# A change to a kernel

A Trainium2 kernel in raw Bass. Each change is traced through the code before it is run; then its result is given, and at the end why.

## The inputs

From the reference program:

~~~python
kernel_name = 'mk_conv_seq_d2_conv_nchw512_3912d8'
~~~

The reference program's inputs, by name, type and shape:

~~~text
x: float32 [8, 512, 32, 32]
L0_conv_Wq: float32 [512, 512]
L0_conv_bq: float32 [512]
L0_conv_Wk: float32 [512, 512]
L0_conv_bk: float32 [512]
L0_conv_Wv: float32 [512, 512]
L0_conv_bv: float32 [512]
L0_conv_Wo: float32 [512, 512]
L0_conv_bo: float32 [512]
L0_conv_Wsp: float32 [8, 512]
L0_conv_bsp: float32 [8]
L0_conv_Wse1: float32 [32, 512]
L0_conv_bse1: float32 [32]
L0_conv_Wse2: float32 [512, 32]
L0_conv_bse2: float32 [512]
L0_conv_gamma: float32 [512]
L0_conv_beta: float32 [512]
L1_conv_PE: float32 [32, 32, 32]
L1_conv_Wq: float32 [256, 512]
L1_conv_bq: float32 [256]
L1_conv_Wk: float32 [256, 512]
L1_conv_bk: float32 [256]
L1_conv_Wv: float32 [512, 512]
L1_conv_bv: float32 [512]
L1_conv_W1: float32 [512, 512]
L1_conv_b1: float32 [512]
L1_conv_W2: float32 [512, 512]
L1_conv_b2: float32 [512]
~~~

## The kernel

This version passes the check below. Parts that the changes do not touch are left out, as marked.

~~~python
from contextlib import ExitStack
import concourse.bass as bass
from concourse import mybir
F32 = mybir.dt.float32
F32R = mybir.dt.float32r
ALU = mybir.AluOpType
ACT = mybir.ActivationFunctionType
AX_X = mybir.AxisListType.X
P = 128
B, C, H, W = 8, 512, 32, 32
N = H * W
HALF = 512
NH = N // HALF
CC = C // P
HEADS = 8
PAIRS = HEADS // 2
D = C // HEADS
NT = N // P
TILES = 2 * NT
GT = TILES // NH
SE = C // 16
G = 7
# ... lines 23 to 25 left out
DQ = 32
QS1 = 2 * DQ
SCALE0 = D ** -0.5
SCALE1 = 1.0 / float(DQ) ** 0.5
FIRST = 0
MISH_TOP = 20.0
V0 = {name: i * CC for i, name in enumerate(["bq", "bk", "bv", "bo", "bse2", "gamma", "beta"])}
# ... lines 33 to 35 left out
def spread(n):
    cell = [i * G // n for i in range(n)]
    return [(cell.index(g), n - cell[::-1].index(g)) for g in range(G)]
def layer0(nc, x, w_qkv, w_out, vec, w_sp, b_sp, w_se1, b_se1, w_se2, ident_d, mask_d, y):
    with ExitStack() as ctx:
        def sb(name, shape, dt=F32):
            return ctx.enter_context(nc.sbuf_tensor(name, shape, dt))
        def ps(name, shape):
            return ctx.enter_context(nc.psum_tensor(name, shape, F32))
        def sem(name):
            return ctx.enter_context(nc.semaphore(name))
        ident = sb("ident0", [P, P])
# ... lines 48 to 61 stand in the diff
        yt = sb("yt", [P, CC, N])
        rstd = sb("rstd", [P, N])
        gate = sb("gate", [HEADS, N])
        rows = sb("rows", [HEADS, G, W])
        cells = sb("cells", [HEADS, G, G])
        wide = sb("wide", [HEADS, G, W])
        mrow = sb("mrow", [HEADS, 3, N])
        pooled = sb("pooled", [P, CC])
# ... lines 70 to 78 stand in the diff
        k2 = [sb(f"k2_{j}", [D + 4, N], F32R) for j in range(2)]
        vt = sb("vt0", [P, NT, P])
        prob = sb("prob", [P, 2, N])
        pt = sb("pt", [P, 2, NT, HALF])
        nmax = sb("nmax0", [P, TILES])
        zsum = sb("zsum0", [P, TILES])
        zinv = sb("zinv0", [P, TILES])
        zrow = sb("zrow", [P, HALF])
# ... lines 87 to 97 stand in the diff
        y_out = sem("y_out")
        sp_ps = sem("sp_ps")
        sp_e = sem("sp_e")
        mask_ok = sem("mask_ok")
        pool_ok = sem("pool_ok")
# ... lines 103 to 112 stand in the diff
        exp_ok = sem("exp_ok")
        t_ps = sem("t_ps")
        pt_a, pt_d = sem("pt_a"), sem("pt_d")
        zinv_ok = sem("zinv_ok")
        o_ps = sem("o_ps")
        zrow_ok = sem("zrow_ok")
# ... lines 119 to 125 left out
        dchain = sem("dchain0")
        COPIES = 6 * 16
        def vec_at(name, c):
# ... lines 129 to 134 stand in the diff
                for dst, src in ((ident, ident_d), (wo, w_out), (vecs, vec), (wsp, w_sp), (bsp[:, 0:1], b_sp),
# ... lines 136 to 142 stand in the diff
                    sp.dma_start(mask_d[:, 0:3, :], mrow[:]).then_inc(mask_out, 16)
                    sp.dma_start(mask_d[:, 3:4, :], mrow[:, 2:3, :]).then_inc(mask_out, 16)
# ... lines 145 to 204 stand in the diff
                    for g in range(NH):
# ... lines 206 to 228 stand in the diff
                            pe.matmul(halves(ps_s[j], g), q1[j][:, t * P:(t + 1) * P], halves(k1[j], g),
                                      start=True, stop=False)
                            mm = pe.matmul(halves(ps_s[j], g), q2[j][:, t * P:(t + 1) * P], halves(k2[j], g),
                                           start=False, stop=True)
                        mm.then_inc(s_ps, 1)
                    def turn(i):
                        pe.wait_ge(exp_ok, it * TILES + i + 1)
                        for h, copied in ((0, pt_a), (1, pt_d)):
                            if i:
                                pe.wait_ge(copied, it * TILES + i)
                            for m in range(4 * h, 4 * h + 4):
                                mm = pe.transpose(ps_t[:, m * P:(m + 1) * P], prob[:, i % 2, m * P:(m + 1) * P],
# ... lines 241 to 304 stand in the diff
                                      lambda c: attn[:, c, :], wo_ps)
# ... lines 306 to 325 stand in the diff
                    act.activation(sez[:], sez[:], ACT.Exp, scale=-1.0).then_inc(see_ok, 1)
                def gated(k):
                    act.wait_ge(cw_ok, k + 1)
# ... lines 329 to 346 stand in the diff
                            act.wait_ge(t_ps, (it * TILES + i) * 2 - 2)
                        act.activation(prob[:, i % 2, :], ps_s[i % 2][:], ACT.Exp, bias=nmax[:, i:i + 1],
                                       accum_out=zsum[:, i:i + 1]).then_inc(exp_ok, 1)
                    def copy_t(i):
                        act.wait_ge(t_ps, (it * TILES + i) * 2 + 1)
                        q = i // 2 % 4
                        act.activation(pt[:, i % 2, 0:4, q * P:(q + 1) * P],
                                       ps_t[:, 0:HALF].rearrange("p (m n) -> p m n", m=4),
                                       ACT.Identity).then_inc(pt_a, 1)
                    def copy_z(g):
# ... lines 357 to 396 stand in the diff
                        act.wait_ge(nrm_ok, b * CC + c + 1)
                        act.activation(yt[:, c, :], yt[:, c, :], ACT.Identity, bias=vec_at("beta", c),
                                       scale=vec_at("gamma", c)).then_inc(res_ok, 1)
                    for c in range(CC):
                        act.wait_ge(res_ok, b * CC + c + 1)
                        act.dma_start(y[bass.ds(b, 1), :, c, :].rearrange("o p n -> (o p) n"),
                                      yt[:, c, :]).then_inc(y_out, 16)
            @block.vector
            def _(dve):
                ch = [0]
                STEPS = 8
                def link(ins, k):
# ... lines 409 to 426 stand in the diff
                    for i, (lo, hi) in enumerate(bins(H)):
                        last = dve.tensor_reduce(rows[:, i, :], pixels[:, :, lo:hi], AX_X, ALU.add)
                    link(last, k)
                    for first in (0, 1):
                        n = bins(H)[first][1] - bins(H)[first][0]
                        last = dve.tensor_scalar(rows[:, first::2, :], rows[:, first::2, :], 1.0 / n, None, ALU.mult)
                    link(last, k)
                    for i, (lo, hi) in enumerate(bins(W)):
                        last = dve.tensor_reduce(cells[:, :, i:i + 1], rows[:, :, lo:hi], AX_X, ALU.add)
                    link(last, k)
                    for first in (0, 1):
                        n = bins(W)[first][1] - bins(W)[first][0]
                        last = dve.tensor_scalar(cells[:, :, first::2], cells[:, :, first::2], 1.0 / n, 0.5,
                                                 ALU.mult, ALU.is_gt)
                    link(last, k)
                    for lo, hi, i in ((*s, i) for i, s in enumerate(spread(W))):
                        last = dve.tensor_copy(wide[:, :, lo:hi], cells[:, :, i:i + 1].broadcast_to([HEADS, G, hi - lo]))
                    link(last, k)
                    for r, (scale, bias) in enumerate(((-NEG_HI, NEG_HI), (-NEG_LO, NEG_LO), (1.0, 0.0))):
                        grid = mrow[:, r, :].rearrange("p (h w) -> p h w", h=H)
                        for i, (lo, hi) in enumerate(spread(H)):
                            last = dve.tensor_scalar(grid[:, lo:hi, :],
# ... lines 449 to 469 stand in the diff
                                          negate=True).then_inc(max_ok, 1)
                    def copy_t(i):
                        q = i // 2 % 4
                        dve.wait_ge(t_ps, (it * TILES + i) * 2 + 2)
                        dve.tensor_copy(pt[:, i % 2, 4:8, q * P:(q + 1) * P],
# ... lines 475 to 518 stand in the diff
                        dve.wait_ge(wo_ps, b * CC + c + 1)
                        if c == 0:
                            dve.wait_ge(y_out, b * CC * 16 + 1)
                        dve.scalar_tensor_tensor(yt[:, c, :], ps_s[c % 2][:], vec_at("bo", c), xf[:, c, :],
                                                 ALU.add, ALU.add).then_inc(y_ok, 1)
# ... lines 524 to 537 stand in the diff
            return ctx.enter_context(nc.sbuf_tensor(name, shape, dt))
        def ps(name, shape):
            return ctx.enter_context(nc.psum_tensor(name, shape, F32))
        def sem(name):
            return ctx.enter_context(nc.semaphore(name))
        w1 = sb("w1", [P, CC, C])
        w2 = sb("w2", [P, CC, C])
        vecs = sb("vecs1", [P, len(V1) * CC])
        bv = sb("bv1", [P, C])
        pos = sb("pos", [P, N])
        wpair = [sb(f"wpair1_{u}", [P, CC, 2 * P]) for u in range(2)]
        xin = sb("xin", [P, CC, N])
        full = sb("full1", [P, N])
        high = sb("high1", [P, N], F32R)
        low = sb("low1", [P, N], F32R)
        ks = [[sb(f"ks{u}_{j}", [P, N], F32R) for j in range(2)] for u in range(2)]
        qs = [[sb(f"qs{u}_{j}", [P, N], F32R) for j in range(2)] for u in range(2)]
        vt = [sb(f"vt1_{u}", [P, NT, P]) for u in range(2)]
        vs = sb("vs", [P, 2, 2, D])
        prob = sb("prob1", [P, 2, 2, N])
        attn = sb("attn1", [P, CC, N])
        hid = sb("hid1", [P, CC, N])
# ... lines 560 to 565 left out
        nmax = sb("nmax1", [P, TILES])
        nms = sb("nms", [P, TILES])
        zsum = sb("zsum1", [P, TILES])
        zinv = sb("zinv1", [P, TILES])
        ps_s = [ps(f"ps1_s{i}", [P, N]) for i in range(2)]
        ps_o = ps("ps1_o", [P, N])
        ps_p = ps("ps1_p", [P, N])
        const_in = sem("const1_in")
        x_in = sem("x1_in")
        r_in = sem("r1_in")
        w_in = [sem("w1_in0"), sem("w1_in1")]
        op_in = sem("op_in")
        out_done = sem("out_done")
        qk_ps = sem("qk1_ps")
        v_ps = sem("v1_ps")
        full_ok, high_ok, low_ok = sem("full1_ok"), sem("high1_ok"), sem("low1_ok")
        v_ok = sem("v1_ok")
        s_ps = sem("s1_ps")
        max_ok = sem("max1_ok")
        nms_ok = sem("nms_ok")
        exp_ok = sem("exp1_ok")
        zinv_ok = sem("zinv1_ok")
# ... lines 588 to 600 left out
        def halves(t, g):
            return t[:, g * HALF:(g + 1) * HALF]
        with nc.Block() as block:
            @block.sync
            def _(sp):
                for dst, src in ((w1, w1_d), (w2, w2_d), (vecs, vec), (pos, pe_d)):
                    sp.dma_start(dst[:], src).then_inc(const_in, 16)
                sp.dma_start(bv[:], bv_d.partition_broadcast(P)).then_inc(const_in, 16)
                for u in range(2):
                    sp.dma_start(wpair[u][:], w_qkv[u]).then_inc(w_in[u], 16)
                sp.dma_start(xin[:], y[0]).then_inc(x_in, 16)
                def operands(k, u):
                    sp.wait_ge(low_ok, k + 1)
                    for j in range(2):
                        q = slice(DQ * j, DQ * j + DQ)
                        kk = slice(QS1 + DQ * j, QS1 + DQ * j + DQ)
                        for quad, (q_part, k_part) in enumerate(((high, high), (high, low), (low, high), (low, low))):
                            own = slice(quad * DQ, quad * DQ + DQ)
                            sp.dma_start(qs[u][j][own, :].bitcast(F32), q_part[q, :].bitcast(F32)).then_inc(op_in, 16)
                            sp.dma_start(ks[u][j][own, :].bitcast(F32), k_part[kk, :].bitcast(F32)).then_inc(op_in, 16)
                def weights(k, u):
                    sp.wait_ge(v_ps, k + 1)
                    sp.dma_start(wpair[u % 2][:], w_qkv[(u + 2) % PAIRS]).then_inc(w_in[u % 2], 16)
                operands(0, 0)
                weights(0, 0)
                sp.sem_inc(out_done, 1)
                with sp.Fori(0, B) as b:
                    nxt = sp.snap((b + 1) % B)
                    for u in range(PAIRS):
                        k = sp.snap(b * PAIRS + u + 1)
                        operands(k, (u + 1) % 2)
                        if u == 0:
                            sp.wait_ge(out_done, b * CC * 16 + 1)
                            sp.dma_start(res[:], y[bass.ds(b, 1)].rearrange("o p c n -> (o p) c n")).then_inc(r_in, 16)
                        weights(k, (u + 1) % PAIRS)
                        if u == PAIRS - 2:
                            sp.dma_start(xin[:], y[bass.ds(nxt, 1)].rearrange("o p c n -> (o p) c n")).then_inc(x_in, 16)
                    for c in range(CC):
                        sp.wait_ge(res_ok, b * CC + c + 2)
                        sp.dma_start(out[bass.ds(b, 1), c * P:(c + 1) * P, :].rearrange("o p n -> (o p) n"),
                                     res[:, c, :]).then_inc(out_done, 16)
                sp.wait_ge(out_done, B * CC * 16 + 1)
                sp.wait_ge(x_in, (B + 1) * 16)
                for u in range(2):
                    sp.wait_ge(w_in[u], (B * PAIRS // 2 + 1 + (u == 0)) * 16)
                sp.wait_ge(op_in, (B * PAIRS + 1) * MOVES)
            @block.tensor
            def _(pe):
                def chunk_product(dst, w, src, done):
                    for g in range(NH):
                        for c in range(CC):
                            mm = pe.matmul(halves(dst, g), w(c), halves(src(c), g), start=c == 0, stop=c == CC - 1)
                    mm.then_inc(done, 1)
                def qk_quarter(k, u, n):
# ... lines 655 to 658 left out
                    if n == 3:
                        mm.then_inc(qk_ps, 1)
                def v_tiles(k, u, tiles):
# ... lines 662 to 665 left out
                    if m == NT - 1:
                        mm.then_inc(v_ps, 1)
                def scores(it, u, t):
                    for j in range(2):
                        pe.wait_ge(exp_ok, it * TILES + 2 * t + j + 1)
                        for g in range(NH):
                            mm = pe.matmul(halves(ps_s[j], g), ks[u % 2][j][:, t * P:(t + 1) * P],
                                           halves(qs[u % 2][j], g), start=True, stop=True)
                        mm.then_inc(s_ps, 1)
# ... lines 675 to 743 left out
                def exps(it, t):
                    for j in range(2):
                        i = 2 * t + j
                        act.wait_ge(nms_ok, it * TILES + i + 1)
                        act.wait_ge(o_ps, it * NT + t + 1)
                        act.activation(prob[:, t % 2, j, :], ps_s[j][:], ACT.Exp, bias=nms[:, i:i + 1],
                                       scale=SCALE1, accum_out=zsum[:, i:i + 1]).then_inc(exp_ok, 1)
# ... lines 751 to 790 left out
                def pair_values(k, u):
                    dve.wait_ge(v_ps, k + 1)
                    dve.tensor_tensor(vt[u % 2][:], ps_p[:].rearrange("p (m n) -> p m n", m=NT),
                                      bv[:, u * P:(u + 1) * P].rearrange("p (o n) -> p o n", o=1)
                                      .broadcast_to([P, NT, P]), ALU.add).then_inc(v_ok, 1)
                def maxima(it, t):
                    for j in range(2):
                        i = 2 * t + j
                        dve.wait_ge(s_ps, it * TILES + i + 1)
                        dve.tensor_reduce(nmax[:, i:i + 1], ps_s[j][:], AX_X, ALU.max,
                                          negate=True).then_inc(max_ok, 1)
                        dve.wait_ge(max_ok, it * TILES + i + 1)
                        dve.tensor_scalar(nms[:, i:i + 1], nmax[:, i:i + 1], SCALE1, None,
                                          ALU.mult).then_inc(nms_ok, 1)
# ... lines 805 to 902 left out
~~~

## The check

Each version is built for the chip and then run in the instruction-level simulator with its race detector on. The run must end, and the outputs must be finite and agree with the reference within bounds. A version can fail by a data race, a semaphore race, a deadlock, NaN or inf, wrong values, a read of memory that it has not written, or a refusal by the build. The simulator fills memory that was never written with NaN and refuses most reads of bytes that still belong to an earlier tile.

## Change 1, to the kernel above

~~~diff
--- before.py
+++ after.py
@@ -48,14 +48,15 @@
         mean_w = sb("mean_w", [P, P])
         wo = sb("wo", [P, CC, C])
         vecs = sb("vecs0", [P, len(V0) * CC])
-        bq8 = sb("bq8", [P, CC])
+        bias = sb("bias", [P, 2])
         eps = sb("eps", [P, 1])
         wsp = sb("wsp", [P, CC, HEADS])
         bsp = sb("bsp", [HEADS, 2])
         wse1 = sb("wse1", [P, CC, SE])
         bse1 = sb("bse1", [SE, 1])
         wse2 = sb("wse2", [SE, C])
-        wpair = sb("wpair0", [P, CC, 3 * P])
+        wqk = sb("wqk", [P, CC, 2 * P])
+        wv = sb("wv", [P, CC, P])
         xraw = sb("xraw", [P, CC, N])
         xf = sb("xf", [P, CC, N])
         attn = sb("attn0", [P, CC, N])
@@ -70,9 +71,9 @@
         hid = sb("hid", [SE, 1])
         sez = sb("sez", [P, CC])
         cw = sb("cw", [P, CC])
-        full = sb("full", [P, N])
-        high = sb("high", [P, N], F32R)
-        low = sb("low", [P, N], F32R)
+        full = sb("full", [P, HALF])
+        high = [sb(f"qk_high{o}", [P, N], F32R) for o in range(2)]
+        low = [sb(f"qk_low{o}", [P, N], F32R) for o in range(2)]
         q1 = [sb(f"q1_{j}", [P, N], F32R) for j in range(2)]
         k1 = [sb(f"k1_{j}", [P, N], F32R) for j in range(2)]
         q2 = [sb(f"q2_{j}", [D + 4, N], F32R) for j in range(2)]
@@ -87,11 +88,11 @@
         ps_s = [ps(f"ps_s{i}", [P, N]) for i in range(2)]
         ps_t = ps("ps_t", [P, N])
         ps_o = ps("ps_o", [P, HALF])
-        ps_z = ps("ps_z", [P, HALF])
+        ps_p = ps("ps_p", [P, HALF])
         const_in = sem("const_in")
         const_ok = sem("const_ok")
         x_in = sem("x_in")
-        w_in = sem("w_in")
+        wqk_in, wv_in = sem("wqk_in"), sem("wv_in")
         mask_out = sem("mask_out")
         mask_in = sem("mask_in")
         q_in, k_in = sem("q_in"), sem("k_in")
@@ -103,10 +104,12 @@
         se1_ps, hid_ok, se2_ps, sez_ok, see_ok = (sem(n) for n in ("se1_ps", "hid_ok", "se2_ps", "sez_ok", "see_ok"))
         cw_ok = sem("cw_ok")
         xf_ok = sem("xf_ok")
-        q_ps, k_ps, v_ps = sem("q_ps"), sem("k_ps"), sem("v_ps")
+        qk_ps = sem("qk_ps")
         full_ok = sem("full_ok")
         high_ok = sem("high_ok")
         low_ok = sem("low_ok")
+        bias_ok = sem("bias_ok")
+        v_ps = sem("v_ps")
         v_ok = sem("v_ok")
         s_ps = sem("s_ps")
         max_ok = sem("max_ok")
@@ -129,6 +132,14 @@
             return vecs[:, V0[name] + c:V0[name] + c + 1]
         def halves(t, g):
             return t[:, g * HALF:(g + 1) * HALF]
+        V_AT = (0, 1)
+        QK_AT = {i: [] for i in range(TILES)}
+        for n in range(4 * CC):
+            QK_AT[2 + n // 2 if n < 4 else n].append((n // CC, n % CC))
+        SP_AT = {i: QK_AT[i] for i in range(GT)}
+        POOL_AT = {2 * c + 2: c for c in range(CC)}
+        SQUEEZE_AT, EXCITE_AT, GATE_AT = 10, 12, 13
+        ENDS = {i: n for i in range(TILES) for n, c in QK_AT[i] if c == CC - 1}
         with nc.Block() as block:
             @block.sync
             def _(sp):
@@ -136,7 +147,12 @@
                                  (wse1, w_se1), (bse1, b_se1), (wse2, w_se2)):
                     sp.dma_start(dst[:] if dst is not bsp else dst, src).then_inc(const_in, 16)
                 sp.dma_start(xraw[:], x[0]).then_inc(x_in, 16)
-                sp.dma_start(wpair[:], w_qkv[0]).then_inc(w_in, 16)
+                def load_qk(pair):
+                    sp.dma_start(wqk[:], w_qkv[pair, :, :, 0:2 * P].rearrange("o p c n -> (o p) c n")).then_inc(wqk_in, 16)
+                def load_v(pair):
+                    sp.dma_start(wv[:], w_qkv[pair, :, :, 2 * P:].rearrange("o p c n -> (o p) c n")).then_inc(wv_in, 16)
+                load_qk(slice(0, 1))
+                load_v(slice(0, 1))
                 sp.wait_ge(const_ok, 1)
                 def gates(k, nxt):
                     sp.wait_ge(mask_ok, k + 1)
@@ -145,60 +161,68 @@
                     sp.wait_ge(xf_ok, k + 1)
                     sp.dma_start(xraw[:], x[nxt].rearrange("o p c n -> (o p) c n")).then_inc(x_in, 16)
                     sp.wait_ge(mask_out, (k + 1) * 32)
-                def project(k, p, nxt):
-                    sp.wait_ge(low_ok, k * 2 + 1)
+                def operands(k, p, own_pair, nxt):
+                    if k is not FIRST:
+                        sp.wait_ge(v_ps, k * 2)
+                        load_v(own_pair)
+                        sp.wait_ge(s_ps, k * TILES)
+                    sp.wait_ge(low_ok, k * 4 + 2)
                     for j in range(2):
                         own = slice(D * j, D * j + D)
-                        sp.dma_start(q1[j][0:D, :].bitcast(F32), high[own, :].bitcast(F32)).then_inc(q_in, 16)
-                        sp.dma_start(q1[j][D:P, :].bitcast(F32), low[own, :].bitcast(F32)).then_inc(q_in, 16)
-                        sp.dma_start(q2[j][0:D, :].bitcast(F32), high[own, :].bitcast(F32)).then_inc(q_in, 16)
+                        sp.dma_start(q1[j][0:D, :].bitcast(F32), high[0][own, :].bitcast(F32)).then_inc(q_in, 16)
+                        sp.dma_start(q1[j][D:P, :].bitcast(F32), low[0][own, :].bitcast(F32)).then_inc(q_in, 16)
+                        sp.dma_start(q2[j][0:D, :].bitcast(F32), high[0][own, :].bitcast(F32)).then_inc(q_in, 16)
                     for j in range(2):
                         one = mask_d[bass.ds(p * 2 + j, 1)].rearrange("o r n -> (o r) n")
                         sp.dma_start(q2[j][D:D + 2, :].bitcast(F32), one[0:2, :]).then_inc(mask_in, 16)
                         sp.dma_start(k2[j][D:D + 2, :].bitcast(F32), one[2:4, :]).then_inc(mask_in, 16)
                         sp.dma_start(k2[j][D + 2:D + 4, :].bitcast(F32), one[0:2, :]).then_inc(mask_in, 16)
-                    sp.wait_ge(low_ok, k * 2 + 2)
+                    sp.wait_ge(low_ok, k * 4 + 4)
                     for j in range(2):
                         own = slice(D * j, D * j + D)
-                        sp.dma_start(k1[j][0:D, :].bitcast(F32), high[own, :].bitcast(F32)).then_inc(k_in, 16)
-                        sp.dma_start(k1[j][D:P, :].bitcast(F32), high[own, :].bitcast(F32)).then_inc(k_in, 16)
-                        sp.dma_start(k2[j][0:D, :].bitcast(F32), low[own, :].bitcast(F32)).then_inc(k_in, 16)
-                    sp.wait_ge(v_ps, k + 1)
-                    sp.dma_start(wpair[:], w_qkv[nxt].rearrange("o p c n -> (o p) c n")).then_inc(w_in, 16)
+                        sp.dma_start(k1[j][0:D, :].bitcast(F32), high[1][own, :].bitcast(F32)).then_inc(k_in, 16)
+                        sp.dma_start(k1[j][D:P, :].bitcast(F32), high[1][own, :].bitcast(F32)).then_inc(k_in, 16)
+                        sp.dma_start(k2[j][0:D, :].bitcast(F32), low[1][own, :].bitcast(F32)).then_inc(k_in, 16)
+                    load_qk(nxt)
                 gates(0, slice(1, 2))
-                project(0, 0, slice(1, 2))
+                operands(0, 0, None, slice(1, 2))
                 with sp.Fori(0, B) as b:
                     ahead = sp.snap((b + 2) % B)
                     with sp.Fori(0, PAIRS - 1) as p:
                         nxt = sp.snap((p + 2) % PAIRS)
-                        project(sp.snap(b * PAIRS + p + 1), p + 1, bass.ds(nxt, 1))
+                        operands(sp.snap(b * PAIRS + p + 1), p + 1, bass.ds(p + 1, 1), bass.ds(nxt, 1))
                     gates(sp.snap(b + 1), bass.ds(ahead, 1))
-                    project(sp.snap(b * PAIRS + PAIRS), 0, slice(1, 2))
+                    operands(sp.snap(b * PAIRS + PAIRS), 0, slice(0, 1), slice(1, 2))
                 sp.wait_ge(y_out, B * CC * 16 + 1)
                 sp.wait_ge(x_in, (B + 2) * 16)
-                sp.wait_ge(w_in, (B * PAIRS + 2) * 16)
+                sp.wait_ge(wqk_in, (B * PAIRS + 2) * 16)
+                sp.wait_ge(wv_in, (B * PAIRS + 1) * 16)
                 sp.wait_ge(mask_in, (B * PAIRS + 1) * COPIES)
                 sp.wait_ge(q_in, (B * PAIRS + 1) * COPIES)
                 sp.wait_ge(k_in, (B * PAIRS + 1) * COPIES)
             @block.tensor
             def _(pe):
-                def spatial(k):
-                    pe.wait_ge(x_in, (k + 1) * 16)
-                    for g in range(NH):
-                        for c in range(CC):
-                            mm = pe.matmul(halves(ps_s[0][0:HEADS], g), wsp[:, c, :], halves(xraw[:, c, :], g),
-                                           start=c == 0, stop=c == CC - 1)
-                    mm.then_inc(sp_ps, 1)
+                def spatial(k, g, c):
+                    if c == 0:
+                        if g:
+                            pe.wait_ge(sp_e, k * 2 + 1)
+                        elif k is not FIRST:
+                            pe.wait_ge(v_ok, (k * PAIRS) * 2)
+                        pe.wait_ge(x_in, (k + 1) * 16)
+                    mm = pe.matmul(ps_p[0:HEADS, :], wsp[:, c, :], halves(xraw[:, c, :], g),
+                                   start=c == 0, stop=c == CC - 1)
+                    if c == CC - 1:
+                        mm.then_inc(sp_ps, 1)
                 def squeeze(k):
-                    pe.wait_ge(pool_ok, k + 1)
-                    for c in range(CC):
-                        mm = pe.matmul(ps_s[1][0:SE, 0:1], wse1[:, c, :], pooled[:, c:c + 1],
+                    pe.wait_ge(pool_ok, (k + 1) * CC)
+                    for c in range(CC):
+                        mm = pe.matmul(ps_p[0:SE, 0:1], wse1[:, c, :], pooled[:, c:c + 1],
                                        start=c == 0, stop=c == CC - 1)
                     mm.then_inc(se1_ps, 1)
                 def excite(k):
                     pe.wait_ge(hid_ok, k + 1)
                     for c in range(CC):
-                        mm = pe.matmul(ps_s[1][:, HALF + c:HALF + c + 1], wse2[:, c * P:(c + 1) * P], hid[:],
+                        mm = pe.matmul(ps_p[:, 1 + c:2 + c], wse2[:, c * P:(c + 1) * P], hid[:],
                                        start=True, stop=True)
                     mm.then_inc(se2_ps, 1)
                 def chunk_product(dst, w, src, done):
@@ -206,23 +230,31 @@
                         for c in range(CC):
                             mm = pe.matmul(halves(dst, g), w(c), halves(src(c), g), start=c == 0, stop=c == CC - 1)
                     mm.then_inc(done, 1)
-                def queries(k):
-                    pe.wait_ge(w_in, (k + 1) * 16)
-                    chunk_product(ps_s[0], lambda c: wpair[:, c, 0:P], lambda c: xf[:, c, :], q_ps)
-                def keys(k):
-                    chunk_product(ps_s[1], lambda c: wpair[:, c, P:2 * P], lambda c: xf[:, c, :], k_ps)
-                def pair_values(k):
-                    pe.wait_ge(full_ok, k * 2 + 1)
-                    for m in range(NT):
+                def quarter(k, n, c, dst):
+                    if n == 0 and c == 0:
+                        pe.wait_ge(wqk_in, (k + 1) * 16)
+                    mm = pe.matmul(dst, wqk[:, c, n // NH * P:(n // NH + 1) * P], halves(xf[:, c, :], n % NH),
+                                   start=c == 0, stop=c == CC - 1)
+                    if c == CC - 1:
+                        mm.then_inc(qk_ps, 1)
+                def queries_keys(k):
+                    for n in range(4):
                         for c in range(CC):
-                            mm = pe.matmul(ps_s[0][:, m * P:(m + 1) * P], xf[:, c, m * P:(m + 1) * P],
-                                           wpair[:, c, 2 * P:3 * P], start=c == 0, stop=c == CC - 1)
-                    mm.then_inc(v_ps, 1)
-                def attend(it, first, rest):
+                            quarter(k, n, c, halves(ps_s[n // NH], n % NH))
+                def attend(it, last):
+                    def values(g):
+                        if g:
+                            pe.wait_ge(v_ok, it * 2 + 1)
+                        else:
+                            pe.wait_ge(wv_in, (it + 1) * 16)
+                            pe.wait_ge(zrow_ok, it * NH + 1)
+                        for m in range(4):
+                            for c in range(CC):
+                                mm = pe.matmul(ps_p[:, m * P:(m + 1) * P], xf[:, c, (4 * g + m) * P:(4 * g + m + 1) * P],
+                                               wv[:, c, :], start=c == 0, stop=c == CC - 1)
+                        mm.then_inc(v_ps, 1)
                     def scores(i):
                         j, t = i % 2, i // 2
-                        if i == 0:
-                            pe.wait_ge(v_ok, it + 1)
                         if i >= 2:
                             pe.wait_ge(exp_ok, it * TILES + i - 1)
                         for g in range(NH):
@@ -241,64 +273,84 @@
                                                   ident[:])
                             mm.then_inc(t_ps, 1)
                     def weigh(g):
-                        last = GT * g + GT - 1
-                        pe.wait_ge(pt_a, it * TILES + last + 1)
-                        pe.wait_ge(pt_d, it * TILES + last + 1)
+                        end = GT * g + GT - 1
+                        pe.wait_ge(pt_a, it * TILES + end + 1)
+                        pe.wait_ge(pt_d, it * TILES + end + 1)
                         if g:
                             pe.wait_ge(at_ok, it * NH + g)
+                        else:
+                            pe.wait_ge(v_ok, it * 2 + 2)
                         for m in range(NT):
                             for j in range(2):
                                 own = slice(D * j, D * j + D)
                                 pe.matmul(ps_o[own, :], vt[:, m, own], pt[:, j, m, :],
                                           start=m == 0, stop=m == NT - 1)
-                        pe.wait_ge(zinv_ok, it * TILES + last + 1)
+                        pe.wait_ge(zinv_ok, it * TILES + end + 1)
+                        if last:
+                            pe.wait_ge(*((sez_ok, b + 2) if g else (sp_e, b * 2 + 4)))
+                        else:
+                            pe.wait_ge(full_ok, (it + 1) * 4 + 2 * g + 2)
                         for t in range(GT // 2):
                             for j in range(2):
                                 i = GT * g + 2 * t + j
-                                mm = pe.matmul(ps_z[D * j:D * j + D, t * P:(t + 1) * P],
+                                mm = pe.matmul(ps_p[D * j:D * j + D, t * P:(t + 1) * P],
                                                zinv[:, i:i + 1].broadcast_to([P, D]), ident[:],
                                                start=True, stop=True)
                         mm.then_inc(o_ps, 1)
+                    def filler(i):
+                        if i in V_AT:
+                            values(V_AT.index(i))
+                        elif last:
+                            if i in SP_AT:
+                                for n, c in SP_AT[i]:
+                                    spatial(b + 1, n, c)
+                            if i == SQUEEZE_AT:
+                                pe.wait_ge(zrow_ok, it * NH + 2)
+                                squeeze(b + 1)
+                            if i == EXCITE_AT:
+                                excite(b + 1)
+                        else:
+                            for n, c in QK_AT[i]:
+                                if c == 0 and n == 0:
+                                    pe.wait_ge(v_ok, it * 2 + 2)
+                                elif c == 0 and n == 2:
+                                    pe.wait_ge(zrow_ok, it * NH + 2)
+                                elif c == 0:
+                                    pe.wait_ge(full_ok, (it + 1) * 4 + n)
+                                quarter(it + 1, n, c, ps_p[:])
                     pe.wait_ge(q_in, (it + 1) * COPIES)
+                    pe.wait_ge(mask_in, (it + 1) * COPIES)
                     pe.wait_ge(k_in, (it + 1) * COPIES)
-                    pe.wait_ge(mask_in, (it + 1) * COPIES)
                     scores(0)
-                    scores(1)
-                    for i in range(TILES - 1):
-                        if i >= 1 and i != GT:
+                    for i in range(TILES):
+                        if i < TILES - 1 and i != GT:
                             scores(i + 1)
+                        if i != GT:
+                            filler(i)
                         turn(i)
+                        if i == GT:
+                            filler(i)
                         if i == GT - 1:
                             scores(i + 2)
                             weigh(0)
-                    pe.wait_ge(exp_ok, it * TILES + TILES - 1)
-                    first()
-                    turn(TILES - 1)
-                    rest()
                     weigh(1)
                 pe.wait_ge(const_in, 8 * 16)
                 pe.wait_ge(const_ok, 1)
-                spatial(0)
+                for g in range(NH):
+                    for c in range(CC):
+                        spatial(FIRST, g, c)
+                pe.wait_ge(sp_e, 2)
                 squeeze(0)
                 excite(0)
                 pe.wait_ge(xf_ok, 1)
-                pe.wait_ge(sp_e, 1)
-                queries(0)
-                keys(0)
-                pair_values(0)
+                queries_keys(0)
                 with pe.Fori(0, B) as b:
                     with pe.Fori(0, PAIRS - 1) as p:
-                        it = pe.snap(b * PAIRS + p)
-                        attend(it, lambda: queries(it + 1), lambda: keys(it + 1))
-                        pair_values(it + 1)
+                        attend(pe.snap(b * PAIRS + p), False)
                     it = pe.snap(b * PAIRS + PAIRS - 1)
-                    attend(it, lambda: spatial(b + 1), lambda: squeeze(b + 1))
-                    excite(b + 1)
-                    pe.wait_ge(sp_e, b + 2)
+                    attend(it, True)
                     pe.wait_ge(at_ok, (b + 1) * NH * PAIRS)
                     for o in range(CC):
-                        if o == 1:
-                            pe.wait_ge(sez_ok, b + 2)
                         if o >= 2:
                             pe.wait_ge(y_ok, b * CC + o - 1)
                         chunk_product(ps_s[o % 2], lambda c: wo[:, c, o * P:(o + 1) * P],
@@ -306,20 +358,18 @@
                     pe.wait_ge(y_ok, (b + 1) * CC)
                     chunk_product(ps_t, lambda c: mean_w[:], lambda c: yt[:, c, :], mean_ps)
                     pe.wait_ge(xf_ok, b + 2)
-                    queries(it + 1)
-                    keys(it + 1)
+                    queries_keys(it + 1)
                     pe.wait_ge(sq_ok, (b + 1) * CC)
                     chunk_product(ps_t, lambda c: mean_w[:], lambda c: attn[:, c, :], var_ps)
-                    pair_values(it + 1)
             @block.scalar
             def _(act):
-                def spatial(k):
-                    act.wait_ge(sp_ps, k + 1)
-                    act.activation(gate[:], ps_s[0][0:HEADS, :], ACT.Exp, bias=bsp[:, 1:2],
+                def spatial(k, g):
+                    act.wait_ge(sp_ps, k * 2 + g + 1)
+                    act.activation(halves(gate, g), ps_p[0:HEADS, :], ACT.Exp, bias=bsp[:, 1:2],
                                    scale=-1.0).then_inc(sp_e, 1)
                 def squeeze(k):
                     act.wait_ge(se1_ps, k + 1)
-                    act.activation(hid[:], ps_s[1][0:SE, 0:1], ACT.Relu, bias=bse1[:],
+                    act.activation(hid[:], ps_p[0:SE, 0:1], ACT.Relu, bias=bse1[:],
                                    scale=1.0 / N).then_inc(hid_ok, 1)
                 def excite(k):
                     act.wait_ge(sez_ok, k + 1)
@@ -329,18 +379,28 @@
                     for c in range(CC):
                         last = act.activation(xf[:, c, :], xraw[:, c, :], ACT.Identity, scale=cw[:, c:c + 1])
                     last.then_inc(xf_ok, 1)
-                def queries(k, p):
-                    act.wait_ge(q_ps, k + 1)
-                    if k is not FIRST:
-                        act.wait_ge(low_ok, k * 2)
-                    act.activation(full[:], ps_s[0][:], ACT.Identity, bias=bq8[:, bass.ds(p, 1)],
-                                   scale=SCALE0).then_inc(full_ok, 1)
-                def keys(k, p):
-                    act.wait_ge(k_ps, k + 1)
-                    act.wait_ge(low_ok, k * 2 + 1)
-                    act.activation(full[:], ps_s[1][:], ACT.Identity,
-                                   bias=vecs[:, bass.ds(p + V0["bk"], 1)]).then_inc(full_ok, 1)
-                def attend(it, steps):
+                def biases(p):
+                    act.activation(bias[:, 0:1], vecs[:, bass.ds(p + V0["bq"], 1)], ACT.Identity, scale=SCALE0)
+                    act.activation(bias[:, 1:2], vecs[:, bass.ds(p + V0["bk"], 1)], ACT.Identity).then_inc(bias_ok, 1)
+                def quarter(k, n, src):
+                    if n == 0:
+                        act.wait_ge(bias_ok, k + 1)
+                    act.wait_ge(qk_ps, k * 4 + n + 1)
+                    if n or k is not FIRST:
+                        act.wait_ge(low_ok, k * 4 + n)
+                    if n < NH:
+                        ins = act.activation(full[:], src, ACT.Identity, bias=bias[:, 0:1], scale=SCALE0)
+                    else:
+                        ins = act.activation(full[:], src, ACT.Identity, bias=bias[:, 1:2])
+                    ins.then_inc(full_ok, 1)
+                def queries_keys(k):
+                    for n in range(4):
+                        quarter(k, n, halves(ps_s[n // NH], n % NH))
+                def attend(it, p, last):
+                    def values(g):
+                        act.wait_ge(v_ps, it * 2 + g + 1)
+                        act.activation(vt[:, 4 * g:4 * g + 4, :], ps_p[:].rearrange("p (m n) -> p m n", m=4),
+                                       ACT.Identity).then_inc(v_ok, 1)
                     def exps(i):
                         act.wait_ge(max_ok, it * TILES + i + 1)
                         if i >= 2:
@@ -357,40 +417,48 @@
                         act.wait_ge(o_ps, it * NH + g + 1)
                         if g:
                             act.wait_ge(mul_ok, it * NH + g)
-                        act.activation(zrow[:], ps_z[:], ACT.Identity).then_inc(zrow_ok, 1)
+                        act.activation(zrow[:], ps_p[:], ACT.Identity).then_inc(zrow_ok, 1)
                     exps(0)
-                    for i in range(TILES - 1):
-                        exps(i + 1)
-                        copy_t(i)
+                    biases(0 if last else p + 1)
+                    for i in range(TILES):
+                        if i < TILES - 1:
+                            exps(i + 1)
                         if i == GT:
                             copy_z(0)
-                    steps[0]()
-                    copy_t(TILES - 1)
-                    steps[1]()
+                        if i in V_AT:
+                            values(V_AT.index(i))
+                        elif not last and i in ENDS:
+                            quarter(it + 1, ENDS[i], ps_p[:])
+                        elif last and i in SP_AT and i in ENDS:
+                            spatial(b + 1, ENDS[i])
+                        elif last and i == SQUEEZE_AT:
+                            squeeze(b + 1)
+                        elif last and i == GATE_AT:
+                            excite(b + 1)
+                        copy_t(i)
                     copy_z(1)
-                act.sem_inc(y_out, 1)
                 act.wait_ge(const_in, 8 * 16)
                 act.wait_ge(const_ok, 1)
-                spatial(0)
+                for g in range(NH):
+                    spatial(0, g)
                 squeeze(0)
                 excite(0)
+                act.sem_inc(y_out, 1)
+                act.sem_inc(zrow_ok, 1)
                 gated(0)
-                queries(FIRST, 0)
-                keys(FIRST, 0)
+                biases(0)
+                queries_keys(FIRST)
                 with act.Fori(0, B) as b:
                     with act.Fori(0, PAIRS - 1) as p:
-                        it = act.snap(b * PAIRS + p)
-                        attend(it, [lambda: queries(it + 1, p + 1), lambda: keys(it + 1, p + 1)])
+                        attend(act.snap(b * PAIRS + p), p, False)
                     it = act.snap(b * PAIRS + PAIRS - 1)
-                    attend(it, [lambda: spatial(b + 1), lambda: squeeze(b + 1)])
-                    excite(b + 1)
+                    attend(it, None, True)
                     act.wait_ge(y_ok, (b + 1) * CC)
                     gated(b + 1)
                     for c in range(CC):
                         act.wait_ge(cen_ok, b * CC + c + 1)
                         act.activation(attn[:, c, :], yt[:, c, :], ACT.Square).then_inc(sq_ok, 1)
-                    queries(it + 1, 0)
-                    keys(it + 1, 0)
+                    queries_keys(it + 1)
                     act.wait_ge(var_ps, b + 1)
                     act.activation(rstd[:], ps_t[:], ACT.Sqrt, bias=eps[:]).then_inc(std_ok, 1)
                     for c in range(CC):
@@ -409,18 +477,18 @@
                     ch[0] += 1
                     ins.then_inc(dchain, 1)
                     dve.wait_ge(dchain, k * STEPS + ch[0])
-                def pool(k):
+                def pool(k, c):
                     dve.wait_ge(x_in, (k + 1) * 16)
-                    dve.tensor_reduce(pooled[:], xraw[:], AX_X, ALU.add).then_inc(pool_ok, 1)
+                    dve.tensor_reduce(pooled[:, c:c + 1], xraw[:, c, :], AX_X, ALU.add).then_inc(pool_ok, 1)
                 def excite(k):
                     dve.wait_ge(se2_ps, k + 1)
-                    dve.tensor_tensor(sez[:], ps_s[1][:, HALF:HALF + CC], vecs[:, V0["bse2"]:V0["bse2"] + CC],
+                    dve.tensor_tensor(sez[:], ps_p[:, 1:1 + CC], vecs[:, V0["bse2"]:V0["bse2"] + CC],
                                       ALU.add).then_inc(sez_ok, 1)
                     dve.wait_ge(see_ok, k + 1)
                     link(dve.tensor_scalar(sez[:], sez[:], 1.0, None, ALU.add), k)
                     dve.reciprocal(cw[:], sez[:]).then_inc(cw_ok, 1)
                 def mask(k):
-                    dve.wait_ge(sp_e, k + 1)
+                    dve.wait_ge(sp_e, (k + 1) * 2)
                     link(dve.tensor_scalar(gate[:], gate[:], 1.0, None, ALU.add), k)
                     link(dve.reciprocal(gate[:], gate[:]), k)
                     pixels = gate[:].rearrange("p (h w) -> p w h", h=H)
@@ -449,21 +517,14 @@
                                                      wide[:, i:i + 1, :].broadcast_to([HEADS, hi - lo, W]),
                                                      scale, bias, ALU.mult, ALU.add)
                     last.then_inc(mask_ok, 1)
-                def split(n, last_in):
-                    dve.wait_ge(full_ok, n)
-                    if last_in is not None:
-                        dve.wait_ge(*last_in)
-                    dve.tensor_copy(high[:], full[:]).then_inc(high_ok, 1)
-                    dve.wait_ge(high_ok, n)
-                    dve.tensor_tensor(low[:], full[:], high[:].bitcast(F32), ALU.subtract).then_inc(low_ok, 1)
-                def queries(k):
-                    split(k * 2 + 1, (k_in, k * COPIES) if k is not FIRST else None)
-                def keys(k):
-                    split(k * 2 + 2, (q_in, (k + 1) * COPIES))
-                def pair_values(k):
-                    dve.wait_ge(v_ps, k + 1)
-                    dve.tensor_copy(vt[:].rearrange("p m n -> p (m n)"), ps_s[0][:]).then_inc(v_ok, 1)
-                def attend(it, p, steps):
+                def split(k, n):
+                    own = (n // NH, n % NH)
+                    dve.wait_ge(full_ok, k * 4 + n + 1)
+                    dve.tensor_copy(halves(high[own[0]], own[1]), full[:]).then_inc(high_ok, 1)
+                    dve.wait_ge(high_ok, k * 4 + n + 1)
+                    dve.tensor_tensor(halves(low[own[0]], own[1]), full[:], halves(high[own[0]], own[1]).bitcast(F32),
+                                      ALU.subtract).then_inc(low_ok, 1)
+                def attend(it, p, last):
                     def maxima(i):
                         dve.wait_ge(s_ps, it * TILES + i + 1)
                         dve.tensor_reduce(nmax[:, i:i + 1], ps_s[i % 2][:], AX_X, ALU.max,
@@ -475,44 +536,46 @@
                                         ps_t[:, HALF:N].rearrange("p (m n) -> p m n", m=4)).then_inc(pt_d, 1)
                         dve.reciprocal(zinv[:, i:i + 1], zsum[:, i:i + 1]).then_inc(zinv_ok, 1)
                     def place(g):
-                        dve.wait_ge(zrow_ok, it * NH + g + 1)
+                        dve.wait_ge(zrow_ok, it * NH + g + 2)
                         dst = attn[:, bass.ds(p, 1), g * HALF:(g + 1) * HALF].rearrange("p o n -> p (o n)")
                         dve.tensor_tensor(dst, ps_o[:], zrow[:], ALU.mult).then_inc(mul_ok, 1)
                         dve.wait_ge(mul_ok, it * NH + g + 1)
                         dve.tensor_scalar(dst, dst, vecs[:, bass.ds(p + V0["bv"], 1)], None,
                                           ALU.add).then_inc(at_ok, 1)
                     maxima(0)
-                    for i in range(TILES - 1):
-                        maxima(i + 1)
-                        copy_t(i)
+                    for i in range(TILES):
+                        if i < TILES - 1:
+                            maxima(i + 1)
                         if i == GT:
                             place(0)
-                    steps[0]()
-                    copy_t(TILES - 1)
-                    steps[1]()
+                        if last and i in POOL_AT:
+                            pool(b + 1, POOL_AT[i])
+                        if last and i == GATE_AT:
+                            excite(b + 1)
+                        if not last and i - 1 in ENDS:
+                            split(it + 1, ENDS[i - 1])
+                        copy_t(i)
+                    if not last:
+                        split(it + 1, 3)
                     place(1)
                 dve.memset(mean_w[:], 1.0 / C)
                 dve.memset(eps[:], 1e-5)
                 for j in range(2):
                     dve.memset(q2[j][D:D + 4, :].bitcast(F32), 1.0)
                 dve.wait_ge(const_in, 8 * 16)
-                dve.tensor_scalar(bq8[:], vecs[:, V0["bq"]:V0["bq"] + CC], SCALE0, None, ALU.mult)
                 dve.tensor_scalar(bsp[:, 1:2], bsp[:, 0:1], -1.0, None, ALU.mult).then_inc(const_ok, 1)
-                pool(0)
+                for c in range(CC):
+                    pool(0, c)
                 excite(0)
                 mask(0)
-                queries(FIRST)
-                keys(FIRST)
-                pair_values(0)
+                for n in range(4):
+                    split(0, n)
                 with dve.Fori(0, B) as b:
                     with dve.Fori(0, PAIRS - 1) as p:
-                        it = dve.snap(b * PAIRS + p)
-                        attend(it, p, [lambda: queries(it + 1), lambda: keys(it + 1)])
-                        pair_values(it + 1)
+                        attend(dve.snap(b * PAIRS + p), p, False)
                     it = dve.snap(b * PAIRS + PAIRS - 1)
-                    attend(it, PAIRS - 1, [lambda: pool(b + 1), lambda: None])
                     ch[0] = 0
-                    excite(b + 1)
+                    attend(it, PAIRS - 1, True)
                     mask(b + 1)
                     assert ch[0] == STEPS, ch[0]
                     for c in range(CC):
@@ -524,14 +587,13 @@
                     dve.wait_ge(mean_ps, b + 1)
                     for c in range(CC):
                         dve.tensor_tensor(yt[:, c, :], yt[:, c, :], ps_t[:], ALU.subtract).then_inc(cen_ok, 1)
-                    queries(it + 1)
-                    keys(it + 1)
+                    for n in range(4):
+                        split(it + 1, n)
                     dve.wait_ge(std_ok, b + 1)
                     dve.reciprocal(rstd[:], rstd[:]).then_inc(inv_ok, 1)
                     dve.wait_ge(inv_ok, b + 1)
                     for c in range(CC):
                         dve.tensor_tensor(yt[:, c, :], yt[:, c, :], rstd[:], ALU.mult).then_inc(nrm_ok, 1)
-                    pair_values(it + 1)
 def layer1(nc, y, w_qkv, w1_d, w2_d, vec, bv_d, pe_d, out):
     with ExitStack() as ctx:
         def sb(name, shape, dt=F32):
~~~

### Trace

1. The diff, in order.
- SBUF: `bq8` becomes `bias` [P,2]; `wpair` splits into `wqk` and `wv`; `full` shrinks to [P,HALF]; `high`/`low` become two [P,N] buffers each.
- PSUM: `ps_z` is renamed `ps_p` and now also serves V, Q/K quarters, spatial, squeeze and excite.
- Semaphores: `wqk_in`, `wv_in`, `qk_ps`, `bias_ok` are new; `w_in`, `q_ps`, `k_ps` go. `zrow_ok` gets an initial increment.
- Schedule tables are added: `V_AT`, `QK_AT`, `SP_AT`, `POOL_AT`, `ENDS`.
- Sync: `project` becomes `operands`.
- Tensor: `filler(i)` is placed among the turns, and the waits in `weigh` change.
- Scalar: `biases`, `quarter` and `values` are new. Vector: per-chunk `pool` and four `split` calls per pair.

2. Constants: NH=2, CC=4, NT=8, TILES=16, GT=8. `QK_AT`: i=2 holds (0,0),(0,1); i=3 holds (0,2),(0,3); 4-7 hold n=1; 8-11 n=2; 12-15 n=3. `ENDS` = {3:0, 7:1, 11:2, 15:3}. `SP_AT` covers n=0,1. `POOL_AT` = {2:0, 4:1, 6:2, 8:3}.

3. Space. `high`/`low` grow by 8192 bytes and `full` falls by 2048. Listed in bytes: constants, weights and small vectors through `wv` 18184; `xraw`, `xf`, `attn`, `yt` 65536; `rstd`, `gate` 8192; `rows`, `cells`, `wide` 1988; `mrow` 12288; small 52; `full`, `high`, `low` 18432; q/k operands 32768; `vt` 4096; `prob` 8192; `pt` 32768; statistics 192; `zrow` 2048. The total is 204736, against about 212992 usable on the Trainium skill's SBUF page. Padding of a few small buffers cannot take 8 KiB. PSUM is 2+2+2+1+1 = 8 banks, exactly full as before.

4. Does any `ps_p` writer overtake a reader in an ordinary pair? For it=0: `values(0)` waits `zrow_ok` 1, met by `act.sem_inc(zrow_ok, 1)`, which follows ACT's `excite(0)` and so its wait on `sez_ok`. `values(1)` waits `v_ok` 1. Quarter 0 waits `v_ok` 2. Quarter 1 (i=4) waits `full_ok` 4+1. `weigh(0)` waits `full_ok` 4+2. Quarter 2 (i=8) waits `zrow_ok` 2: the initial one plus `copy_z(0)`. Quarter 3 waits `full_ok` 7, `weigh(1)` waits 8, and the next `values(0)` waits `zrow_ok` 3, which is `copy_z(1)`. Every handover is held.

5. Does an accumulation get cut by another `start=True` in its bank? Quarter 0 spans i=2 and 3, with only `ps_s` and `ps_t` writes between; later quarters likewise. V's four column groups each finish before the next starts. The Trainium skill's PSUM page says such a start clears bits, not data, so finished columns survive. The excite columns 1-4 are single matmuls.

6. Last pair, b=0, it=3. `spatial(1,0,0)` waits `v_ok` 8 = (3+1)*2. Half 1 waits `sp_e` 3, `weigh(0)` waits `sp_e` 4. ACT's evacuations come at i=3 and 7, giving counts 3 and 4. Squeeze at 10 waits `zrow_ok` 8 and `pool_ok` 8; excite at 12 waits `hid_ok` 2; `weigh(1)` waits `sez_ok` 2, so DVE has read columns 1-4. The old `sez_ok` wait before o==1 protected `ps_s[1]`, which excite no longer uses.

7. Can the interleaving lock? PE at i does scores(i+1), filler(i), turn(i); ACT does exps(i+1), evacuation, copy_t(i); DVE does maxima(i+1), split or pool, copy_t(i).
- i=7: PE issues scores(8), filler, turn(7), scores(9), `weigh(0)`. That needs `full_ok` +2 from ACT's quarter 1, which needs `low_ok` +1 from DVE i=4. All earlier.
- i=8: ACT exps(9) has scores(9); `copy_z(0)` follows `weigh(0)`. PE's turn(8) precedes filler(8), so its wait on `zrow_ok` does not block `copy_t(8)`.
- i=13, last: DVE does maxima(14) before `excite`, so ACT passes exps(14), sends `see_ok`, and DVE goes on.
- i=15: quarter 3 needs `low_ok` +3 from DVE i=12; `split(...,3)` follows copy_t(15). No cycle.

8. Weights. `wqk_in` is 16 at first and (k+2)*16 after `operands(k)`; `quarter(it+1)` waits (it+2)*16. The load follows `low_ok` k*4+4, so PE has finished reading. Pairs: k=0 loads 1, the loop loads 2, 3, 0, and the batch end loads 1. `wv_in` is (k+1)*16, issued after `v_ps` k*2, with pair p+1 or 0. The final waits (32+2)*16 and (32+1)*16 agree. SP loads the weights for k+1 only from events of k and k-1, so it cannot lock.

9. Are q/k operands overwritten while used? `sp.wait_ge(s_ps, k * TILES)` ends all scores of pair k-1. Are `high`/`low` overwritten while the DMAs read them, now that `split` has lost its `k_in`/`q_in` waits? DVE split(it+1,0) comes at i=4 after `s_ps`; PE had waited for the full `q_in`, `mask_in` and `k_in` before scores(0). DVE thus inherits completion. At a batch's end the same history holds.

10. `scores(0)` lost its `v_ok` wait. Its bank `ps_s[0]` was last read by exps(14), and turn(15) waited for all exps. After `queries_keys`, the reads by ACT lie behind `low_ok`, hence behind `k_in`. `vt` is rewritten after `v_ps`, which follows the previous `weigh(1)` on PE, where matmuls complete in order; `weigh(0)` waits `v_ok` it*2+2.

11. `full`: each ACT write waits `low_ok` k*4+n, so DVE's previous reads ended. `bias`: `bias_ok` is it+2 after attend's `biases`, as `quarter(it+1,0)` waits; the overwrite follows exps(0), hence DVE's consumption of the previous quarters. `place(g)` waits `zrow_ok` it*2+g+2, matching the initial offset. `zrow` is rewritten after `mul_ok` or after a later DVE maximum.

12. Links: `excite` uses one and `mask` seven, so `ch[0]` is 8; it is now reset before the attend that contains `excite`. `is FIRST` paths get literal 0. ACT reads of `ps_p` are legal, with matching [P,4,128] shapes. ACT and PE touch `queries_keys` halves in different banks.

13. No fault was found. The riskiest access is the shared bank `ps_p`, closed by `pe.wait_ge(*((sez_ok, b + 2) if g else (sp_e, b * 2 + 4)))` and its `full_ok` and `zrow_ok` counterparts. The forecast is that this version passes.

Verdict before the run: it passes the check (chance of passing: 88 in 100).

### Result

The version passed the check.

## Why change 1 passed

A near version deadlocked:

~~~text
DeadlockException: Deadlock detected!
simulate(): machine quiescent with 5 timeline(s) still parked — deadlock:
  The program has branches, so an instruction said to be still to come may never run.
  Core 0: SP is stuck at I-236 (DMACopy, kernel.py:153): v_ps (Sem126) is 64 and must be >= 66. Everything found on this core that adds to it has run; PE I-812 (Matmult, kernel.py:253) is the last in program order.
  Core 0: PL is stuck at I-2610 (EventSemaphore): barrier_Pool_Activation_PE_DVE_SP_gather (Sem96) is 3 and must be >= 4. SP I-2607 (Drain, just before kernel.py:669) would add 1, but comes 7 instructions after I-236, where SP is stuck; 4 more instructions would add to it.
[cut]
~~~

From that version to this one:

~~~diff
--- before.py
+++ after.py
@@ -162,6 +162,8 @@
                     sp.dma_start(xraw[:], x[nxt].rearrange("o p c n -> (o p) c n")).then_inc(x_in, 16)
                     sp.wait_ge(mask_out, (k + 1) * 32)
-                def operands(k, p, nxt):
+                def operands(k, p, own_pair, nxt):
                     if k is not FIRST:
+                        sp.wait_ge(v_ps, k * 2)
+                        load_v(own_pair)
                         sp.wait_ge(s_ps, k * TILES)
                     sp.wait_ge(low_ok, k * 4 + 2)
@@ -183,19 +185,17 @@
                         sp.dma_start(k2[j][0:D, :].bitcast(F32), low[1][own, :].bitcast(F32)).then_inc(k_in, 16)
                     load_qk(nxt)
-                    sp.wait_ge(v_ps, k * 2 + 2)
-                    load_v(nxt)
                 gates(0, slice(1, 2))
-                operands(0, 0, slice(1, 2))
+                operands(0, 0, None, slice(1, 2))
                 with sp.Fori(0, B) as b:
                     ahead = sp.snap((b + 2) % B)
                     with sp.Fori(0, PAIRS - 1) as p:
                         nxt = sp.snap((p + 2) % PAIRS)
-                        operands(sp.snap(b * PAIRS + p + 1), p + 1, bass.ds(nxt, 1))
+                        operands(sp.snap(b * PAIRS + p + 1), p + 1, bass.ds(p + 1, 1), bass.ds(nxt, 1))
                     gates(sp.snap(b + 1), bass.ds(ahead, 1))
-                    operands(sp.snap(b * PAIRS + PAIRS), 0, slice(1, 2))
+                    operands(sp.snap(b * PAIRS + PAIRS), 0, slice(0, 1), slice(1, 2))
                 sp.wait_ge(y_out, B * CC * 16 + 1)
                 sp.wait_ge(x_in, (B + 2) * 16)
                 sp.wait_ge(wqk_in, (B * PAIRS + 2) * 16)
-                sp.wait_ge(wv_in, (B * PAIRS + 2) * 16)
+                sp.wait_ge(wv_in, (B * PAIRS + 1) * 16)
                 sp.wait_ge(mask_in, (B * PAIRS + 1) * COPIES)
                 sp.wait_ge(q_in, (B * PAIRS + 1) * COPIES)
~~~

The place most easily broken is sync's last trip. `operands(sp.snap(b * PAIRS + PAIRS), 0, slice(0, 1), slice(1, 2))` reaches k = 32 at b = 7, while only 32 attends, it = 0 to 31, exist. Each attend runs `values` for g = 0 and 1, and each call increments `v_ps` once, so the count ends at 64.

The passing line `sp.wait_ge(v_ps, k * 2)` asks for 64 there. It concerns the pair already consumed, which is what frees `wv`; only then does `load_v(own_pair)` fetch pair k's weights. One initial load plus k = 1 to 32 gives 33, matching `sp.wait_ge(wv_in, (B * PAIRS + 1) * 16)`. `values(0)` of pair `it` waits for load it + 1, and the selected pairs agree: 0, then p + 1, then 0 at a batch's end.

The near version instead ended with `sp.wait_ge(v_ps, k * 2 + 2)` before `load_v(nxt)`. At k = 32 that asks for 66, the values of a pair whose attend never runs. The message says so: `v_ps` "is 64 and must be >= 66", and every increment found on the core has run. The Pool barrier at 3 of 4 follows from sync being stuck. The deciding rule comes from code and message: a wait needs an increment that will run.

On a chip. No chip run of this version is shown, and a pass in the simulator leaves that open.

The trace in hindsight. The forecast was right. Step 8 decided it, with `v_ps` k*2 and 33 V loads, but it did not put k = 32 into that wait: 64 needed, 32 * 2 = 64 supplied.

Step 8 is false in "only from events of k and k-1": `gates(sp.snap(b + 1), bass.ds(ahead, 1))` also stands ahead of the batch-end `operands`, with waits on `mask_ok`, `xf_ok` and `mask_out`.

Step 11 is false in "each ACT write waits `low_ok` k*4+n": `if n or k is not FIRST` exempts the first, which has no earlier reader.

The run settles, for the simulator, the `ps_p` handovers and the queue order of step 7.

To carry over. When a prefetch loop runs one trip beyond its consumers, put the last trip's index into each wait: a wait on work that only a further consumer trip would do, as `v_ps` for pair 32, has no increment there, while a wait on the pair just consumed does. A wait on the coming pair is safe only if that work is also done ahead: `low_ok` for pair 32 is, through the batch-end `queries_keys` and `split` calls.
